# A change to a kernel

A Trainium2 kernel in Tile for eight cores. Each change is traced through the code before it is run; then its result is given, and at the end why.

## The inputs

The reference program's inputs, by name, type and shape, before any split over the cores:

~~~text
x: bfloat16 [8, 512, 32, 32]
L0_conv_Wq: bfloat16 [512, 512]
L0_conv_bq: bfloat16 [512]
L0_conv_Wk: bfloat16 [512, 512]
L0_conv_bk: bfloat16 [512]
L0_conv_Wv: bfloat16 [512, 512]
L0_conv_bv: bfloat16 [512]
L0_conv_Wp: bfloat16 [512, 512]
L0_conv_bp: bfloat16 [512]
L1_conv_g_w: bfloat16 [256, 512]
L1_conv_g_b: bfloat16 [256]
L1_conv_theta_w: bfloat16 [256, 512]
L1_conv_theta_b: bfloat16 [256]
L1_conv_phi_w: bfloat16 [256, 512]
L1_conv_phi_b: bfloat16 [256]
L1_conv_W_w: bfloat16 [512, 256]
L1_conv_W_b: bfloat16 [512]
L1_conv_gamma: bfloat16 [512]
L1_conv_beta: bfloat16 [512]
~~~

## The kernel

This version passes the check below.

~~~python
from contextlib import ExitStack
import concourse.bass as bass
import concourse.tile as tile
from concourse import mybir
from concourse.libnrt import (
    PhysicalAddress,
    get_dma_mask_from_physical,
    logical_to_physical_core_id,
)
from concourse.masks import make_identity
BF = mybir.dt.bfloat16
F32 = mybir.dt.float32
ALU = mybir.AluOpType
ACTF = mybir.ActivationFunctionType
AX = mybir.AxisListType
PE = mybir.EngineType.PE
DVE = mybir.EngineType.DVE
ACT = mybir.EngineType.Activation
POOL = mybir.EngineType.Pool
P = 128
NB = 8
C = 512
N = 1024
HALF = 512
EPS = 1e-5
RZ_LO = 1e30
RZ_HI = 1e20
M_ALL = NB * N
WARM = 8
def input_shard_spec():
    return {"x": (("core_a", "core_b", "hbm"), None, None, None)}
def kernel(tc, ins, outs):
    nc = tc.nc
    with ExitStack() as ctx:
        _emit(ctx, tc, nc, ins, outs[0])
def _emit(ctx, tc, nc, ins, out):
    cp = ctx.enter_context(tc.tile_pool(name="consts", bufs=1))
    wk = ctx.enter_context(tc.tile_pool(name="work", bufs=2))
    psM = ctx.enter_context(tc.tile_pool(name="psM", bufs=2, space=bass.MemoryType.PSUM))
    psS_ctx = tc.tile_pool(name="psS", bufs=3, space=bass.MemoryType.PSUM)
    psS = psS_ctx.__enter__()
    late_pool = []
    pid = nc.partition_id()
    xin = ins["x"][:].rearrange("b (k p) h w -> p (b k) (h w)", p=P)
    x = cp.tile([P, 4, N], BF, name="x")
    wkT = cp.tile([P, 4, C], BF, name="wkT")
    wqT = cp.tile([P, 4, C], BF, name="wqT")
    wvT = cp.tile([P, 4, C], BF, name="wvT")
    wpT = cp.tile([P, 4, C], BF, name="wpT")
    tpwT = cp.tile([P, 4, C], BF, name="tpwT")
    gwT = cp.tile([P, 4, 256], BF, name="gwT")
    wwT = cp.tile([P, 2, C], BF, name="wwT")
    gwN = cp.tile([P, 2, C], BF, name="gwN")
    def wload(dst, src, lo, hi, base=0):
        nc.sync.dma_start_transpose(out=dst[:, :, base + lo:base + hi], in_=src[lo:hi, :])
    def col(name, key, k, eng):
        t = cp.tile([P, k], BF, name=name + "_b")
        eng.dma_start(out=t[:], in_=ins[key][:].rearrange("(k p) -> p k", p=P))
        return t
    warm = cp.tile([P, HALF], BF, name="warm")
    nc.vector.memset(warm[:], 0.0)
    wload(wkT, ins["L0_conv_Wk"], 0, 128)
    def xload(eng, k, hh):
        eng.dma_start(out=x[:, k:k + 2, hh * HALF:(hh + 1) * HALF], in_=xin[:, k:k + 2, hh * HALF:(hh + 1) * HALF])
    for k, hh in ((0, 0), (2, 0), (0, 1)):
        xload(nc.scalar, k, hh)
    wload(wqT, ins["L0_conv_Wq"], 0, 128)
    xload(nc.sync, 2, 1)
    bv = cp.tile([P, C], BF, name="bv")
    nc.scalar.dma_start(out=bv[:], in_=ins["L0_conv_bv"][:].unsqueeze(0).broadcast_to([P, C]))
    wload(wvT, ins["L0_conv_Wv"], 0, 256)
    wload(wkT, ins["L0_conv_Wk"], 128, 256)
    wload(wqT, ins["L0_conv_Wq"], 128, 256)
    wload(wkT, ins["L0_conv_Wk"], 256, 512)
    wload(wqT, ins["L0_conv_Wq"], 256, 512)
    wload(wvT, ins["L0_conv_Wv"], 256, 512)
    wload(wpT, ins["L0_conv_Wp"], 0, 512)
    wload(tpwT, ins["L1_conv_theta_w"], 0, 256)
    wload(tpwT, ins["L1_conv_phi_w"], 0, 256, base=256)
    wload(gwT, ins["L1_conv_g_w"], 0, 256)
    wload(wwT, ins["L1_conv_W_w"], 0, 512)
    nc.sync.dma_start(out=gwN[:], in_=ins["L1_conv_g_w"][:].rearrange("(k p) c -> p k c", p=P))
    ident = cp.tile([P, P], BF, name="ident")
    make_identity(nc, ident[:])
    bk_b = col("bk", "L0_conv_bk", 4, nc.gpsimd)
    bq_b = col("bq", "L0_conv_bq", 4, nc.gpsimd)
    ones = cp.tile([P, P], BF, name="ones")
    nc.gpsimd.memset(ones[:], 1.0)
    mhalf = cp.tile([P, 1], F32, name="mhalf")
    nc.gpsimd.memset(mhalf[:], -0.5)
    late = [("bp", "L0_conv_bp", 4), ("gb", "L1_conv_g_b", 2), ("wb", "L1_conv_W_b", 4),
            ("gamma", "L1_conv_gamma", 4), ("beta", "L1_conv_beta", 4)]
    late_b = [col(n, k, w, nc.sync) for n, k, w in late]
    tpb = cp.tile([P, C], BF, name="tpb")
    nc.sync.dma_start(out=tpb[:, 0:256], in_=ins["L1_conv_theta_b"][:].unsqueeze(0).broadcast_to([P, 256]))
    nc.sync.dma_start(out=tpb[:, 256:512], in_=ins["L1_conv_phi_b"][:].unsqueeze(0).broadcast_to([P, 256]))
    def cast(name, t):
        f = cp.tile([P, t.shape[1]], F32, name=name)
        nc.vector.tensor_copy(f[:], t[:])
        return f
    K = [cp.tile([P, N], BF, name=f"K{p}") for p in range(4)]
    V = cp.tile([P, 8, 8, 66], BF, name="V")
    nc.gpsimd.memset(V[:, :, :, 64:65], 1.0)
    oT = cp.tile([P, 4, 8, P], BF, name="oT")
    O = [cp.tile([P, 4, HALF], BF, name=f"O{h}") for h in range(2)]
    x1 = [cp.tile([P, 4, HALF], BF, name=f"x1_{h}") for h in range(2)]
    tp = [cp.tile([P, C], BF, name=f"tp{i}") for i in range(8)]
    g = [cp.tile([P, 2, HALF], BF, name=f"g{h}") for h in range(2)]
    rz = cp.tile([P, 8, 8], F32, name="rz")
    z = [cp.tile([P, N], BF, name=f"z{j}") for j in range(4)]
    st = [cp.tile([P, 2, 2], F32, name=f"st{j}") for j in range(4)]
    zall = [cp.tile([P, 7, N], BF, name=f"zall{j}") for j in range(4)]
    stall = [cp.tile([P, 8, 2, 2], F32, name=f"stall{j}") for j in range(4)]
    Q = {}
    E = {}
    AVs = {}
    def mtile():
        return psM.tile([P, 512], F32, name="pm", tag="pm")
    def bank():
        return psS.tile([P, 2, 512], F32, name="s", tag="s")
    turn = [0]
    def tbank():
        turn[0] += 1
        if late_pool and turn[0] % 4:
            return late_pool[0].tile([P, 512], F32, name="t", tag="t", bufs=6)
        return mtile()
    def acc(pm, ops, lo=0, hi=None):
        n = len(ops)
        for k in range(lo, n if hi is None else hi):
            nc.tensor.matmul(pm, lhsT=ops[k][0], rhs=ops[k][1], start=k == 0, stop=k == n - 1)
    def kops(p, h):
        return [(wkT[:, k, p * P:(p + 1) * P], x[:, k, h * HALF:(h + 1) * HALF]) for k in range(4)]
    def e_K(pm, p, h):
        nc.vector.tensor_scalar(out=K[p][:, h * HALF:(h + 1) * HALF], in0=pm,
                                scalar1=bk[:, p:p + 1], scalar2=None, op0=ALU.add)
    def u_K(p, h):
        pm = mtile()
        acc(pm[:], kops(p, h))
        e_K(pm[:], p, h)
    def qops(p, h):
        return [(wqT[:, k, p * P:(p + 1) * P], x[:, k, h * HALF:(h + 1) * HALF]) for k in range(4)]
    def e_Q(pm, p, h):
        Q[(p, h)] = q = wk.tile([P, HALF], BF, name="Q", tag="Q", bufs=3)
        nc.vector.tensor_scalar(out=q[:], in0=pm, scalar1=bq[:, p:p + 1], scalar2=None, op0=ALU.add)
    def u_Q(p, h):
        pm = mtile()
        acc(pm[:], qops(p, h))
        e_Q(pm[:], p, h)
    def vstep(pm, mb, c):
        acc(pm, [(x[:, k, mb * P:(mb + 1) * P], wvT[:, k, c * 256:(c + 1) * 256]) for k in range(4)])
    def e_V(pm, mb, c):
        nc.vector.tensor_tensor(
            out=V[:, mb:mb + 2, 4 * c:4 * c + 4, 0:64], in0=pm.rearrange("p (m h d) -> p m h d", m=2, d=64),
            in1=bv[:, c * 256:(c + 1) * 256].rearrange("p (h d) -> p h d", d=64).unsqueeze(1).broadcast_to([P, 2, 4, 64]),
            op=ALU.add)
    def new_E(p, h):
        E[(p, h)] = wk.tile([P, 8, 2, HALF], BF, name="E", tag="E", bufs=2)
    def qk(p, h, m):
        if m == 0:
            new_E(p, h)
        s = bank()
        q = Q[(p, h)]
        for j in range(2):
            nc.tensor.matmul(s[:, j, :], lhsT=K[p][64 * j:64 * j + 64, m * P:(m + 1) * P],
                             rhs=q[64 * j:64 * j + 64, :], start=True, stop=True)
        return s
    def ex(s, p, h, m):
        nc.scalar.activation(out=E[(p, h)][:, m, :, :], in_=s[:], func=ACTF.Exp, scale=0.125)
    def avv(pm):
        return pm[:, 0:260].rearrange("p (b d) -> p b d", d=65)
    def m_AV(pm, p, h, j, nbs):
        e = E[(p, h)]
        for nb in nbs:
            acc(avv(pm)[:, nb, :], [(e[:, m, j, nb * P:(nb + 1) * P], V[:, m, 2 * p + j, 0:65]) for m in range(8)])
    def e_AV(pm, p, h, j):
        hd = 2 * p + j
        r = rz[:, hd, 4 * h:4 * h + 4]
        nc.vector.reciprocal(out=r, in_=avv(pm)[:, :, 64])
        nc.vector.tensor_tensor(out=oT[:, p, 4 * h:4 * h + 4, j * 64:j * 64 + 64], in0=avv(pm)[:, :, 0:64],
                                in1=r.unsqueeze(2).broadcast_to([P, 4, 64]), op=ALU.mult)
    def u_AV(p, h, j):
        pm = tbank()
        m_AV(pm, p, h, j, range(4))
        e_AV(pm, p, h, j)
    def u_D(p, h):
        nc.sync.dma_start_transpose(out=O[h][:, p, :].rearrange("c (b n) -> c b n", n=P),
                                    in_=oT[:, p, 4 * h:4 * h + 4, :].rearrange("n b c -> n (b c)"))
    def u_T(p, h):
        pm = tbank().bitcast(BF)
        for nb in range(4):
            nc.tensor.transpose(pm[:, nb * P:(nb + 1) * P], oT[:, p, 4 * h + nb, :], ident[:])
        nc.vector.tensor_copy(O[h][:, p, :], pm[:, 0:512])
    def pops(oc, h):
        return [(wpT[:, k, oc * P:(oc + 1) * P], O[h][:, k, :]) for k in range(4)]
    def e_P(pm, oc, h):
        nc.vector.scalar_tensor_tensor(out=x1[h][:, oc, :], in0=pm, scalar=bp[:, oc:oc + 1],
                                       in1=x[:, oc, h * HALF:(h + 1) * HALF], op0=ALU.add, op1=ALU.add)
    def u_P(oc, h):
        pm = tbank()
        acc(pm[:], pops(oc, h))
        e_P(pm[:], oc, h)
    def tops(i):
        h, nb = divmod(i, 4)
        return [(x1[h][:, k, nb * P:(nb + 1) * P], tpwT[:, k, :]) for k in range(4)]
    def e_TP(pm, i):
        nc.vector.tensor_tensor(out=tp[i][:], in0=pm, in1=tpb[:], op=ALU.add)
    def u_TP(i):
        pm = tbank()
        acc(pm[:], tops(i))
        e_TP(pm[:], i)
    def gops(gc, h):
        return [(gwT[:, k, gc * P:(gc + 1) * P], x1[h][:, k, :]) for k in range(4)]
    def e_G(pm, gc, h, act):
        if act:
            nc.scalar.activation(out=g[h][:, gc, :], in_=pm, func=ACTF.Identity, bias=gb[:, gc:gc + 1])
        else:
            nc.vector.tensor_scalar(out=g[h][:, gc, :], in0=pm, scalar1=gb[:, gc:gc + 1], scalar2=None, op0=ALU.add)
    def u_G(gc, h, act=False):
        pm = tbank()
        acc(pm[:], gops(gc, h))
        e_G(pm[:], gc, h, act)
    f = cp.tile([P, 2, 256], BF, name="f")
    okt = cp.tile([P, 64], F32, name="okt")
    cnt = cp.tile([P, 1], F32, name="cnt")
    badp = cp.tile([P, 1], BF, name="badp")
    badc = cp.tile([P, 1], F32, name="badc")
    badall = cp.tile([P, NB], F32, name="badall")
    flag = cp.tile([P, 1], mybir.dt.int32, name="flag")
    a2 = cp.tile([P, 2, C], BF, name="a2")
    A0 = cp.tile([P, 4, P], BF, name="A0")
    wb0 = cp.tile([P, 1], F32, name="wb0")
    def fops(cc):
        return [(tp[i][:, cc * P:(cc + 1) * P], tp[i][:, 256:512]) for i in range(8)]
    def e_f(pm, cc):
        if cc == 0:
            nc.vector.tensor_scalar(out=f[:, cc, :], in0=pm, scalar1=1.0 / N, scalar2=None, op0=ALU.mult)
        else:
            nc.scalar.activation(out=f[:, cc, :], in_=pm, func=ACTF.Copy, scale=1.0 / N)
    def aops(dc, lo, hi):
        return [(f[:, cc, dc * P:(dc + 1) * P], wwT[:, cc, lo:hi]) for cc in range(2)]
    def e_a2(pm, dc, lo, hi):
        if dc == 0:
            nc.vector.tensor_copy(a2[:, dc, lo:hi], pm)
        else:
            nc.scalar.copy(out=a2[:, dc, lo:hi], in_=pm)
    def slow_attention():
        for h in range(2):
            for p in range(4):
                if h == 0:
                    u_K(p, 0)
                    u_K(p, 1)
                u_Q(p, h)
                new_E(p, h)
                q, e = Q[(p, h)], E[(p, h)]
                nc.vector.tensor_scalar(out=q[:], in0=q[:], scalar1=0.125, scalar2=None, op0=ALU.mult)
                for j in range(2):
                    lo, hi = 64 * j, 64 * j + 64
                    for nb in range(4):
                        s = [tbank() for _ in range(2)]
                        nm = wk.tile([P, 2], F32, name="nm", tag="nm")
                        for c in range(2):
                            nc.tensor.matmul(s[c][:], lhsT=q[lo:hi, nb * P:(nb + 1) * P],
                                             rhs=K[p][lo:hi, c * HALF:(c + 1) * HALF], start=True, stop=True)
                            nc.vector.tensor_reduce(out=nm[:, c:c + 1], in_=s[c][:], axis=AX.X, op=ALU.max, negate=True)
                        nc.vector.tensor_tensor(out=nm[:, 0:1], in0=nm[:, 0:1], in1=nm[:, 1:2], op=ALU.min)
                        en = z[nb]
                        for c in range(2):
                            nc.scalar.activation(out=en[:, c * HALF:(c + 1) * HALF], in_=s[c][:], func=ACTF.Exp,
                                                 bias=nm[:, 0:1])
                        pt = tbank().bitcast(BF)
                        for m in range(8):
                            nc.tensor.transpose(pt[:, m * P:(m + 1) * P], en[:, m * P:(m + 1) * P], ident[:])
                        nc.scalar.copy(out=e[:, :, j, nb * P:(nb + 1) * P],
                                       in_=pt[:, 0:1024].rearrange("p (m n) -> p m n", n=P))
                u_AV(p, h, 0)
                u_AV(p, h, 1)
                u_T(p, h)
    def part(opsf, ids, hi):
        pms = []
        for i in ids:
            o = opsf(i)
            pm = tbank()[:, 0:o[0][1].shape[-1]]
            acc(pm, o, 0, hi)
            pms.append(pm)
        return pms
    def rest(opsf, evac, ids, pms, lo):
        for pm, i in zip(pms, ids):
            acc(pm, opsf(i), lo)
            evac(pm, i)
    zpm = []
    def flag_check():
        rzf = rz[:].rearrange("p a b -> p (a b)")
        nc.vector.tensor_scalar(out=okt[:], in0=rzf, scalar1=RZ_LO, scalar2=None, op0=ALU.is_ge)
        nc.vector.scalar_tensor_tensor(out=okt[:], in0=rzf, scalar=RZ_HI, in1=okt[:], op0=ALU.is_le, op1=ALU.mult,
                                       accum_out=cnt[:])
        nc.vector.tensor_scalar(out=badp[:], in0=cnt[:], scalar1=64.0, scalar2=None, op0=ALU.is_lt)
    def flag_sum():
        pm = tbank()
        nc.tensor.matmul(pm[:, 0:1], lhsT=ones[:], rhs=badp[:], start=True, stop=True)
        nc.vector.tensor_copy(badc[:], pm[:, 0:1])
    def tail(first):
        p1, eP1 = (lambda oc: pops(oc, 1)), (lambda pm, oc: e_P(pm, oc, 1))
        if first:
            pa = part(p1, (0, 1), 3)
            u_T(3, 1)
            flag_check()
            pa += part(p1, (2, 3), 3)
            rest(p1, eP1, range(4), pa, 3)
        else:
            for oc in range(4):
                for h in range(2):
                    u_P(oc, h)
            for i in range(4):
                u_TP(i)
        pa = part(tops, (4, 5), 3)
        rest(tops, e_TP, (4, 5), pa, 3)
        u_TP(6)
        u_TP(7)
        if first:
            flag_sum()
        for cc in range(2):
            pm = part(fops, (cc,), 8)[0]
            e_f(pm, cc)
        zpm[:] = [tbank() for _ in range(2)]
        for h in range(2):
            nc.tensor.matmul(zpm[h][:], lhsT=ident[:], rhs=x1[h][:, 0, :], start=True, stop=False)
        for dc in range(2):
            pm = part(lambda d: aops(d, 0, P), (dc,), 2)[0]
            e_a2(pm, dc, 0, P)
        gpm = tbank()
        acc(gpm[:], gops(0, 0), 0, 2)
        for i in range(2):
            pm = tbank()
            for k in range(2):
                acc(pm[:, k * P:(k + 1) * P],
                    [(gwN[:, dc, (2 * i + k) * P:(2 * i + k + 1) * P], a2[:, dc, 0:P]) for dc in range(2)])
            src = pm[:, 0:2 * P].rearrange("p (k c) -> p k c", k=2)
            if i == 0:
                nc.vector.tensor_copy(A0[:, 0:2, :], src)
            else:
                nc.scalar.copy(out=A0[:, 2:4, :], in_=src)
        pm = tbank()
        acc(pm[:, 0:1], [(a2[:, dc, 0:P], late_b[1][:, dc:dc + 1]) for dc in range(2)])
        nc.vector.tensor_tensor(out=wb0[:], in0=pm[:, 0:1], in1=wb[:, 0:1], op=ALU.add)
        acc(gpm[:], gops(0, 0), 2)
        e_G(gpm[:], 0, 0, True)
    def a2_rest():
        for dc in range(2):
            pm = tbank()[:, 0:C - P]
            acc(pm, aops(dc, P, C))
            e_a2(pm, dc, P, C)
    def zstage(js):
        for j in js:
            if j == 1:
                a2_rest()
                u_G(1, 0, act=True)
                u_G(0, 1, act=True)
                u_G(1, 1, act=True)
            if j == 0:
                pms, bias = zpm, wb0[:]
            else:
                pms, bias = [tbank() for _ in range(2)], wb[:, j:j + 1]
                for h in range(2):
                    nc.tensor.matmul(pms[h][:], lhsT=ident[:], rhs=x1[h][:, j, :], start=True, stop=False)
            for h in range(2):
                pm = pms[h][:]
                if j == 0:
                    ops = [(A0[:, k, :], x1[h][:, k, :]) for k in range(4)]
                else:
                    ops = [(a2[:, dc, j * P:(j + 1) * P], g[h][:, dc, :]) for dc in range(2)]
                for i, (l, r) in enumerate(ops):
                    nc.tensor.matmul(pm, lhsT=l, rhs=r, start=False, stop=i == len(ops) - 1)
                zs = z[j][:, h * HALF:(h + 1) * HALF]
                sq = wk.tile([P, HALF], BF, name="sq", tag="sq")
                if j == 0 and h == 1:
                    nc.vector.tensor_scalar(out=zs, in0=pm, scalar1=bias, scalar2=0.0, op0=ALU.add,
                                            op1=ALU.add, accum_out=st[j][:, 0, h:h + 1])
                    nc.vector.scalar_tensor_tensor(out=sq[:], in0=zs, scalar=1.0, in1=zs, op0=ALU.mult, op1=ALU.mult,
                                                   accum_out=st[j][:, 1, h:h + 1])
                else:
                    nc.scalar.activation(out=zs, in_=pm, func=ACTF.Identity, bias=bias,
                                         accum_out=st[j][:, 0, h:h + 1])
                    nc.scalar.activation(out=sq[:], in_=pm, func=ACTF.Square, bias=bias,
                                         accum_out=st[j][:, 1, h:h + 1])
    def split(ops, evac, cost):
        box = []
        def one():
            box.append(mtile())
            acc(box[0][:, 0:ops()[0][1].shape[-1]], ops(), 0, 2)
        def two():
            o = ops()
            pm = box[0][:, 0:o[0][1].shape[-1]]
            acc(pm, o, 2)
            evac(pm)
        return [(cost / 2, one), (cost / 2, two)]
    def av1(p, h, j, last):
        box = []
        def one():
            box.append(mtile())
            m_AV(box[0], p, h, j, (0, 1))
        def two():
            m_AV(box[0], p, h, j, (2, 3))
            e_AV(box[0], p, h, j)
            if last:
                u_D(p, h)
        return [(0.58, one), (0.58, two)]
    def av_(p, h):
        return av1(p, h, 0, False) + av1(p, h, 1, True)
    def Us(ops, evac):
        return split(ops, evac, 1.05)
    def UK_(p, h):
        return Us(lambda: kops(p, h), lambda pm: e_K(pm, p, h))
    def UQ_(p, h):
        return Us(lambda: qops(p, h), lambda pm: e_Q(pm, p, h))
    def UP(oc, h):
        return Us(lambda: pops(oc, h), lambda pm: e_P(pm, oc, h))
    def UTP(i):
        return Us(lambda: tops(i), lambda pm: e_TP(pm, i))
    def UV(mb, c):
        box = []
        def one():
            box.append(mtile())
            vstep(box[0][:, 0:256], mb, c)
        def two():
            vstep(box[0][:, 256:512], mb + 1, c)
            e_V(box[0][:], mb, c)
        return [(0.53, one), (0.53, two)]
    VA = [UV(mb, 0) for mb in (0, 2, 4, 6)]
    VB = [UV(mb, 1) for mb in (0, 2, 4, 6)]
    memo = {}
    def once(fn):
        def get(*a):
            if (fn, a) not in memo:
                memo[(fn, a)] = fn(*a)
            return memo[(fn, a)]
        return get
    av, UK, UQ = once(av_), once(UK_), once(UQ_)
    fill = {
        0: UK(1, 0) + UK(1, 1) + UQ(1, 0) + VA[0] + VA[1] + VA[2] + VA[3],
        1: UK(2, 0) + UK(2, 1) + UQ(2, 0) + VB[0] + av(0, 0),
        2: UK(3, 0) + UK(3, 1) + UQ(3, 0) + VB[1] + VB[2] + av(1, 0),
        3: VB[3] + UQ(0, 1) + av(2, 0),
        4: UQ(1, 1) + av(3, 0) + UQ(2, 1),
        5: UQ(3, 1) + av(0, 1) + UP(0, 0) + UP(1, 0),
        6: UP(2, 0) + UP(3, 0) + av(1, 1) + UTP(0) + UTP(1),
        7: UTP(2) + av(2, 1),
    }
    units = []
    for kk in range(8):
        total = sum(c for c, _ in fill[kk])
        at = 0.0
        for c, u in fill[kk]:
            at += c
            units.append((8 * kk + 8.0 * at / total - 0.01, u))
    units += [(64, lambda: u_TP(3))]
    with tc.manual_schedule(engines={PE, DVE, ACT}):
        wps = bank()
        for i in range(WARM):
            nc.tensor.matmul(wps[:, i % 2, :], lhsT=warm[:, 0:P], rhs=warm[:], start=True, stop=True)
        bk = cast("bk", bk_b)
        bq = cast("bq", bq_b)
        u_K(0, 0)
        u_Q(0, 0)
        u_K(0, 1)
        done = 0
        cast_late = False
        for t0 in range(0, 64, 3):
            ts = [(t // 8 % 4, t // 32, t % 8) for t in range(t0, min(t0 + 3, 64))]
            ss = [qk(*t) for t in ts]
            for s, t in zip(ss, ts):
                ex(s, *t)
            if t0 >= 15 and not cast_late:
                cast_late = True
                bp, gb, wb, gamma, beta = [cast(n, t) for (n, _, _), t in zip(late, late_b)]
                nc.vector.tensor_scalar(out=gamma[:], in0=gamma[:], scalar1=float(M_ALL) ** 0.5, scalar2=None,
                                        op0=ALU.mult)
            while done < len(units) and units[done][0] <= min(t0 + 3, 64):
                units[done][1]()
                done += 1
        psS_ctx.__exit__(None, None, None)
        late_pool.append(ctx.enter_context(tc.tile_pool(name="psT", bufs=1, space=bass.MemoryType.PSUM)))
        u_AV(3, 1, 0)
        u_AV(3, 1, 1)
        tail(True)
        zstage((0, 1, 2, 3))
    gate = cp.tile([P, 3], BF, name="gate")
    nc.gpsimd.tensor_copy(gate[:], O[1][:, 0:3, HALF - 1])
    near = (1, 2, 3)
    engines = {}
    p0 = logical_to_physical_core_id(0, 0)
    for r in range(1, NB):
        engines[r] = get_dma_mask_from_physical(logical_to_physical_core_id(r, 0), p0).bit_count()
    def exchange(first):
        shared = [t[:] for t in zall] + [t[:, 0:7] for t in stall] + ([badall[:]] if first else [])
        with tc.collective(replica_groups=[list(range(NB))], shared_outs=shared, sems=14 if first else 13) as cc:
            s_st, s_a, s_b, s_loc = cc.sems[0:4], cc.sems[4:8], cc.sems[8:12], cc.sems[12]
            if first:
                cc.remote_dma_broadcast_einops(badall[:].unsqueeze(2), badc[:], remote_sem=cc.sems[13],
                                               repeat="R p f -> S p R f")
            for arm in tc.SwitchCoreId([POOL], n=128):
                me = int(arm) % 128
                r = arm.logical % 8
                dst = logical_to_physical_core_id(arm.logical - r, arm.node_id_4)
                pa = PhysicalAddress.from_phys(dst, node_id=arm.node_id_4)
                if r == 0:
                    cc.wait_entry_barrier(synchronizes=shared)
                    continue
                mask = get_dma_mask_from_physical(me, dst)
                to = dict(pid=pa.pnc, routing_id=pa.rid, dma_engine_mask=mask, local_sem=s_loc)
                for j in range(4):
                    cc.remote_dma(stall[j][:, r - 1], st[j][:], remote_sem=s_st[j], **to)
                    cc.remote_dma(zall[j][:, r - 1, :], z[j][:], remote_sem=(s_a if r in near else s_b)[j], **to)
                cc.wait_inc(s_loc, 8 * mask.bit_count(), acquire_for_writing=[t[:] for t in st + z],
                            block_collective=True)
            n_st = sum(engines.values())
            n_a = sum(engines[r] for r in near)
            n_b = n_st - n_a
            if first:
                cc.wait_inc(cc.sems[13], 16, acquire=[badall[:]])
                nc.vector.tensor_reduce(out=flag[:], in_=badall[:], axis=AX.X, op=ALU.max)
            with tc.If(pid == 0):
                ov = out[:].rearrange("b (k p) h w -> k p b (h w)", p=P)
                with tc.manual_schedule(engines={DVE, POOL}):
                    for j in range(4):
                        nc.vector.tensor_copy(stall[j][:, 7], st[j][:])
                        cc.wait_inc(s_st[j], n_st, acquire=[stall[j][:, 0:7]])
                        tot = wk.tile([P, 2], F32, name="tot", tag="tot")
                        nc.vector.tensor_reduce(out=tot[:], in_=stall[j][:].rearrange("p r s h -> p s r h"),
                                                axis=AX.XY, op=ALU.add)
                        var = wk.tile([P, 1], F32, name="var", tag="var")
                        nc.vector.scalar_tensor_tensor(out=var[:], in0=tot[:, 0:1], scalar=1.0 / M_ALL, in1=tot[:, 0:1],
                                                       op0=ALU.mult, op1=ALU.mult)
                        nc.vector.scalar_tensor_tensor(out=var[:], in0=tot[:, 1:2], scalar=M_ALL * EPS, in1=var[:],
                                                       op0=ALU.add, op1=ALU.subtract)
                        rstd = wk.tile([P, 1], F32, name="rstd", tag="rstd")
                        nc.gpsimd.tensor_tensor(out=rstd[:], in0=var[:], in1=mhalf[:], op=ALU.pow)
                        mg = wk.tile([P, 1], F32, name="mg", tag="mg")
                        nc.vector.scalar_tensor_tensor(out=mg[:], in0=tot[:, 0:1], scalar=1.0 / M_ALL,
                                                       in1=gamma[:, j:j + 1], op0=ALU.mult, op1=ALU.mult)
                        sc = wk.tile([P, 2], F32, name="sc", tag="sc")
                        nc.vector.tensor_tensor(out=sc[:, 0:1], in0=rstd[:], in1=gamma[:, j:j + 1], op=ALU.mult)
                        nc.vector.scalar_tensor_tensor(out=sc[:, 1:2], in0=rstd[:], scalar=mg[:],
                                                       in1=beta[:, j:j + 1], op0=ALU.mult, op1=ALU.subtract)
                        for b in range(NB):
                            if b == 1:
                                cc.wait_inc(s_a[j], n_a, acquire=[zall[j][:, 0:3, :]])
                            if b == 4:
                                cc.wait_inc(s_b[j], n_b, acquire=[zall[j][:, 3:7, :]])
                            src = z[j][:] if b == 0 else zall[j][:, b - 1, :]
                            dst = K[j][:] if b == 0 else src
                            w = HALF if j == 0 and b == 0 else N
                            for lo in range(0, N, w):
                                nc.vector.tensor_scalar(out=dst[:, lo:lo + w], in0=src[:, lo:lo + w], scalar1=sc[:, 0:1],
                                                        scalar2=sc[:, 1:2], op0=ALU.mult, op1=ALU.subtract)
                                (nc.sync if first else nc.gpsimd).dma_start(out=ov[j, :, b, lo:lo + w],
                                                                            in_=dst[:, lo:lo + w])
    exchange(True)
    bad = nc.values_load(flag[0:1, 0:1], engines=[PE, DVE, ACT, POOL])
    with tc.If(bad):
        with tc.manual_schedule(engines={PE, DVE, ACT}):
            slow_attention()
            tail(False)
            zstage((0, 1, 2, 3))
        exchange(False)
~~~

## The check

Each version is built for the chip and then run in the instruction-level simulator with its race detector on. The run must end, and the outputs must be finite and agree with the reference within bounds. A version can fail by a data race, a semaphore race, a deadlock, NaN or inf, wrong values, a read of memory that it has not written, or a refusal by the build. The simulator fills memory that was never written with NaN and refuses most reads of bytes that still belong to an earlier tile. Tile gives a tile its slot at its first write; tiles of one tag take their slots in the order in which the code first writes them, while other ready work may be reordered; a deadlock over slots is found when the kernel is built. The race detector takes semaphore waits and drains, with what follows from them, as order. Queue order serves between TensorE's matmuls and transposes, except in the row-tile case below; on another engine it does not order a compute instruction's write after an earlier compute instruction's read, whatever the distance. It also counts as data races, when nothing orders them, two engines on one PSUM bank and 32-partition quadrant, reads included; two matmuls from different row tiles of one tiling mode into one bank and quadrant; and two Pool instructions in which different Q7 cores both read or both write the same 16 partitions, the cores being counted from each operand's start partition. A wait on an engine's compute instruction covers its earlier compute instructions. Most reads of SBUF or PSUM bytes last written under another tensor's name are refused, padding included.

## Change 1, to the kernel above

~~~diff
--- before.py
+++ after.py
@@ -48,7 +48,6 @@
     wvT = cp.tile([P, 4, C], BF, name="wvT")
     wpT = cp.tile([P, 4, C], BF, name="wpT")
     tpwT = cp.tile([P, 4, C], BF, name="tpwT")
-    gwT = cp.tile([P, 4, 256], BF, name="gwT")
     wwT = cp.tile([P, 2, C], BF, name="wwT")
     gwN = cp.tile([P, 2, C], BF, name="gwN")
     def wload(dst, src, lo, hi, base=0):
@@ -77,7 +76,6 @@
     wload(wpT, ins["L0_conv_Wp"], 0, 512)
     wload(tpwT, ins["L1_conv_theta_w"], 0, 256)
     wload(tpwT, ins["L1_conv_phi_w"], 0, 256, base=256)
-    wload(gwT, ins["L1_conv_g_w"], 0, 256)
     wload(wwT, ins["L1_conv_W_w"], 0, 512)
     nc.sync.dma_start(out=gwN[:], in_=ins["L1_conv_g_w"][:].rearrange("(k p) c -> p k c", p=P))
     ident = cp.tile([P, P], BF, name="ident")
@@ -105,12 +103,11 @@
     O = [cp.tile([P, 4, HALF], BF, name=f"O{h}") for h in range(2)]
     x1 = [cp.tile([P, 4, HALF], BF, name=f"x1_{h}") for h in range(2)]
     tp = [cp.tile([P, C], BF, name=f"tp{i}") for i in range(8)]
-    g = [cp.tile([P, 2, HALF], BF, name=f"g{h}") for h in range(2)]
     rz = cp.tile([P, 8, 8], F32, name="rz")
     z = [cp.tile([P, N], BF, name=f"z{j}") for j in range(4)]
-    st = [cp.tile([P, 2, 2], F32, name=f"st{j}") for j in range(4)]
+    st = [cp.tile([P, 12 if j == 0 else 4], F32, name=f"st{j}") for j in range(4)]
     zall = [cp.tile([P, 7, N], BF, name=f"zall{j}") for j in range(4)]
-    stall = [cp.tile([P, 8, 2, 2], F32, name=f"stall{j}") for j in range(4)]
+    stall = [cp.tile([P, 8, 12 if j == 0 else 4], F32, name=f"stall{j}") for j in range(4)]
     Q = {}
     E = {}
     AVs = {}
@@ -118,12 +115,16 @@
         return psM.tile([P, 512], F32, name="pm", tag="pm")
     def bank():
         return psS.tile([P, 2, 512], F32, name="s", tag="s")
-    turn = [0]
-    def tbank():
+    turn, wide = [0], [True]
+    def tbank(seq=None):
+        if not late_pool:
+            return mtile()
         turn[0] += 1
-        if late_pool and turn[0] % 4:
-            return late_pool[0].tile([P, 512], F32, name="t", tag="t", bufs=6)
-        return mtile()
+        seq = seq or ("zt,t,zt,pm" if wide[0] else "t,pm").split(",")
+        tag = seq[turn[0] % len(seq)]
+        if tag == "pm":
+            return mtile()
+        return late_pool[0].tile([P, 512], F32, name=tag, tag=tag, bufs=4 if tag == "zt" else 2)
     def acc(pm, ops, lo=0, hi=None):
         n = len(ops)
         for k in range(lo, n if hi is None else hi):
@@ -208,17 +209,6 @@
         pm = tbank()
         acc(pm[:], tops(i))
         e_TP(pm[:], i)
-    def gops(gc, h):
-        return [(gwT[:, k, gc * P:(gc + 1) * P], x1[h][:, k, :]) for k in range(4)]
-    def e_G(pm, gc, h, act):
-        if act:
-            nc.scalar.activation(out=g[h][:, gc, :], in_=pm, func=ACTF.Identity, bias=gb[:, gc:gc + 1])
-        else:
-            nc.vector.tensor_scalar(out=g[h][:, gc, :], in0=pm, scalar1=gb[:, gc:gc + 1], scalar2=None, op0=ALU.add)
-    def u_G(gc, h, act=False):
-        pm = tbank()
-        acc(pm[:], gops(gc, h))
-        e_G(pm[:], gc, h, act)
     f = cp.tile([P, 2, 256], BF, name="f")
     okt = cp.tile([P, 64], F32, name="okt")
     cnt = cp.tile([P, 1], F32, name="cnt")
@@ -227,8 +217,8 @@
     badall = cp.tile([P, NB], F32, name="badall")
     flag = cp.tile([P, 1], mybir.dt.int32, name="flag")
     a2 = cp.tile([P, 2, C], BF, name="a2")
-    A0 = cp.tile([P, 4, P], BF, name="A0")
-    wb0 = cp.tile([P, 1], F32, name="wb0")
+    A = [cp.tile([P, 4, P], BF, name=f"A{j}") for j in range(4)]
+    wbz = cp.tile([P, 4], F32, name="wbz")
     def fops(cc):
         return [(tp[i][:, cc * P:(cc + 1) * P], tp[i][:, 256:512]) for i in range(8)]
     def e_f(pm, cc):
@@ -287,7 +277,7 @@
         for pm, i in zip(pms, ids):
             acc(pm, opsf(i), lo)
             evac(pm, i)
-    zpm = []
+    zpm = {}
     def flag_check():
         rzf = rz[:].rearrange("p a b -> p (a b)")
         nc.vector.tensor_scalar(out=okt[:], in0=rzf, scalar1=RZ_LO, scalar2=None, op0=ALU.is_ge)
@@ -321,67 +311,66 @@
         for cc in range(2):
             pm = part(fops, (cc,), 8)[0]
             e_f(pm, cc)
-        zpm[:] = [tbank() for _ in range(2)]
+        wide[0] = False
+        ident_z(0)
+        a2_part(0, P)
+        ident_z(1)
+        A_part(0)
+        a2_part(P, 2 * P)
+        z_part(0)
+        A_part(1)
+        a2_part(2 * P, C)
+        z_part(1)
+        A_part(2)
+        ident_z(2)
+        A_part(3)
+        ident_z(3)
+        z_part(2)
+        z_part(3)
+        wide[0] = True
+    def ident_z(j):
+        zpm[j] = [tbank(["zt"]) for _ in range(2)]
         for h in range(2):
-            nc.tensor.matmul(zpm[h][:], lhsT=ident[:], rhs=x1[h][:, 0, :], start=True, stop=False)
+            nc.tensor.matmul(zpm[j][h][:], lhsT=ident[:], rhs=x1[h][:, j, :], start=True, stop=False)
+    def a2_part(lo, hi):
         for dc in range(2):
-            pm = part(lambda d: aops(d, 0, P), (dc,), 2)[0]
-            e_a2(pm, dc, 0, P)
-        gpm = tbank()
-        acc(gpm[:], gops(0, 0), 0, 2)
+            pm = tbank()[:, 0:hi - lo]
+            acc(pm, aops(dc, lo, hi))
+            e_a2(pm, dc, lo, hi)
+    def A_part(j):
+        js = slice(j * P, (j + 1) * P)
         for i in range(2):
             pm = tbank()
             for k in range(2):
                 acc(pm[:, k * P:(k + 1) * P],
-                    [(gwN[:, dc, (2 * i + k) * P:(2 * i + k + 1) * P], a2[:, dc, 0:P]) for dc in range(2)])
+                    [(gwN[:, dc, (2 * i + k) * P:(2 * i + k + 1) * P], a2[:, dc, js]) for dc in range(2)])
             src = pm[:, 0:2 * P].rearrange("p (k c) -> p k c", k=2)
-            if i == 0:
-                nc.vector.tensor_copy(A0[:, 0:2, :], src)
-            else:
-                nc.scalar.copy(out=A0[:, 2:4, :], in_=src)
-        pm = tbank()
-        acc(pm[:, 0:1], [(a2[:, dc, 0:P], late_b[1][:, dc:dc + 1]) for dc in range(2)])
-        nc.vector.tensor_tensor(out=wb0[:], in0=pm[:, 0:1], in1=wb[:, 0:1], op=ALU.add)
-        acc(gpm[:], gops(0, 0), 2)
-        e_G(gpm[:], 0, 0, True)
-    def a2_rest():
-        for dc in range(2):
-            pm = tbank()[:, 0:C - P]
-            acc(pm, aops(dc, P, C))
-            e_a2(pm, dc, P, C)
-    def zstage(js):
-        for j in js:
-            if j == 1:
-                a2_rest()
-                u_G(1, 0, act=True)
-                u_G(0, 1, act=True)
-                u_G(1, 1, act=True)
+            if i == 0 and j < 3:
+                nc.vector.tensor_copy(A[j][:, 0:2, :], src)
+                continue
+            if i == 1:
+                acc(pm[:, 2 * P:2 * P + 1], [(a2[:, dc, js], late_b[1][:, dc:dc + 1]) for dc in range(2)])
+            nc.scalar.copy(out=A[j][:, 2 * i:2 * i + 2, :], in_=src)
+            if i == 1:
+                nc.scalar.activation(out=wbz[:, j:j + 1], in_=pm[:, 2 * P:2 * P + 1], func=ACTF.Identity,
+                                     bias=wb[:, j:j + 1])
+    def z_part(j):
+        bias = wbz[:, j:j + 1]
+        for h in range(2):
+            pm = zpm[j][h][:]
+            for k in range(4):
+                nc.tensor.matmul(pm, lhsT=A[j][:, k, :], rhs=x1[h][:, k, :], start=False, stop=k == 3)
+            zs = z[j][:, h * HALF:(h + 1) * HALF]
             if j == 0:
-                pms, bias = zpm, wb0[:]
-            else:
-                pms, bias = [tbank() for _ in range(2)], wb[:, j:j + 1]
-                for h in range(2):
-                    nc.tensor.matmul(pms[h][:], lhsT=ident[:], rhs=x1[h][:, j, :], start=True, stop=False)
-            for h in range(2):
-                pm = pms[h][:]
-                if j == 0:
-                    ops = [(A0[:, k, :], x1[h][:, k, :]) for k in range(4)]
-                else:
-                    ops = [(a2[:, dc, j * P:(j + 1) * P], g[h][:, dc, :]) for dc in range(2)]
-                for i, (l, r) in enumerate(ops):
-                    nc.tensor.matmul(pm, lhsT=l, rhs=r, start=False, stop=i == len(ops) - 1)
-                zs = z[j][:, h * HALF:(h + 1) * HALF]
-                sq = wk.tile([P, HALF], BF, name="sq", tag="sq")
-                if j == 0 and h == 1:
-                    nc.vector.tensor_scalar(out=zs, in0=pm, scalar1=bias, scalar2=0.0, op0=ALU.add,
-                                            op1=ALU.add, accum_out=st[j][:, 0, h:h + 1])
-                    nc.vector.scalar_tensor_tensor(out=sq[:], in0=zs, scalar=1.0, in1=zs, op0=ALU.mult, op1=ALU.mult,
-                                                   accum_out=st[j][:, 1, h:h + 1])
-                else:
-                    nc.scalar.activation(out=zs, in_=pm, func=ACTF.Identity, bias=bias,
-                                         accum_out=st[j][:, 0, h:h + 1])
-                    nc.scalar.activation(out=sq[:], in_=pm, func=ACTF.Square, bias=bias,
-                                         accum_out=st[j][:, 1, h:h + 1])
+                nc.vector.bn_stats(out=st[0][:, 6 * h:6 * h + 6], in_=pm)
+                nc.scalar.activation(out=zs, in_=pm, func=ACTF.Identity, bias=bias)
+                continue
+            sq = wk.tile([P, HALF], BF, name="sq", tag="sq")
+            nc.scalar.activation(out=zs, in_=pm, func=ACTF.Identity, bias=bias, accum_out=st[j][:, h:h + 1])
+            nc.scalar.activation(out=sq[:], in_=pm, func=ACTF.Square, bias=bias, accum_out=st[j][:, 2 + h:3 + h])
+        if j == 0:
+            means = st[0][:].rearrange("p (g s) -> p g s", s=3)[:, :, 1]
+            nc.vector.tensor_scalar(out=means, in0=means, scalar1=bias, scalar2=None, op0=ALU.add)
     def split(ops, evac, cost):
         box = []
         def one():
@@ -472,7 +461,7 @@
             if t0 >= 15 and not cast_late:
                 cast_late = True
                 bp, gb, wb, gamma, beta = [cast(n, t) for (n, _, _), t in zip(late, late_b)]
-                nc.vector.tensor_scalar(out=gamma[:], in0=gamma[:], scalar1=float(M_ALL) ** 0.5, scalar2=None,
+                nc.vector.tensor_scalar(out=gamma[:, 1:4], in0=gamma[:, 1:4], scalar1=float(M_ALL) ** 0.5, scalar2=None,
                                         op0=ALU.mult)
             while done < len(units) and units[done][0] <= min(t0 + 3, 64):
                 units[done][1]()
@@ -482,7 +471,6 @@
         u_AV(3, 1, 0)
         u_AV(3, 1, 1)
         tail(True)
-        zstage((0, 1, 2, 3))
     gate = cp.tile([P, 3], BF, name="gate")
     nc.gpsimd.tensor_copy(gate[:], O[1][:, 0:3, HALF - 1])
     near = (1, 2, 3)
@@ -523,19 +511,28 @@
                 with tc.manual_schedule(engines={DVE, POOL}):
                     for j in range(4):
                         nc.vector.tensor_copy(stall[j][:, 7], st[j][:])
+                        if j == 0:
+                            m2 = stall[0][:, 7, 2:3]
+                            nc.vector.tensor_scalar(out=m2, in0=m2, scalar1=M_ALL * EPS, scalar2=None, op0=ALU.add)
                         cc.wait_inc(s_st[j], n_st, acquire=[stall[j][:, 0:7]])
                         tot = wk.tile([P, 2], F32, name="tot", tag="tot")
-                        nc.vector.tensor_reduce(out=tot[:], in_=stall[j][:].rearrange("p r s h -> p s r h"),
-                                                axis=AX.XY, op=ALU.add)
-                        var = wk.tile([P, 1], F32, name="var", tag="var")
-                        nc.vector.scalar_tensor_tensor(out=var[:], in0=tot[:, 0:1], scalar=1.0 / M_ALL, in1=tot[:, 0:1],
-                                                       op0=ALU.mult, op1=ALU.mult)
-                        nc.vector.scalar_tensor_tensor(out=var[:], in0=tot[:, 1:2], scalar=M_ALL * EPS, in1=var[:],
-                                                       op0=ALU.add, op1=ALU.subtract)
                         rstd = wk.tile([P, 1], F32, name="rstd", tag="rstd")
-                        nc.gpsimd.tensor_tensor(out=rstd[:], in0=var[:], in1=mhalf[:], op=ALU.pow)
+                        if j == 0:
+                            nc.vector.bn_aggr(out=tot[:], in_=stall[j][:].rearrange("p r s -> p (r s)"))
+                            mean, var = 1.0, tot[:, 1:2]
+                        else:
+                            nc.vector.tensor_reduce(out=tot[:], in_=stall[j][:].rearrange("p r (s h) -> p s r h", h=2),
+                                                    axis=AX.XY, op=ALU.add)
+                            mean = 1.0 / M_ALL
+                            v = wk.tile([P, 1], F32, name="var", tag="var")
+                            nc.vector.scalar_tensor_tensor(out=v[:], in0=tot[:, 0:1], scalar=1.0 / M_ALL,
+                                                           in1=tot[:, 0:1], op0=ALU.mult, op1=ALU.mult)
+                            nc.vector.scalar_tensor_tensor(out=v[:], in0=tot[:, 1:2], scalar=M_ALL * EPS, in1=v[:],
+                                                           op0=ALU.add, op1=ALU.subtract)
+                            var = v[:]
+                        nc.gpsimd.tensor_tensor(out=rstd[:], in0=var, in1=mhalf[:], op=ALU.pow)
                         mg = wk.tile([P, 1], F32, name="mg", tag="mg")
-                        nc.vector.scalar_tensor_tensor(out=mg[:], in0=tot[:, 0:1], scalar=1.0 / M_ALL,
+                        nc.vector.scalar_tensor_tensor(out=mg[:], in0=tot[:, 0:1], scalar=mean,
                                                        in1=gamma[:, j:j + 1], op0=ALU.mult, op1=ALU.mult)
                         sc = wk.tile([P, 2], F32, name="sc", tag="sc")
                         nc.vector.tensor_tensor(out=sc[:, 0:1], in0=rstd[:], in1=gamma[:, j:j + 1], op=ALU.mult)
@@ -560,5 +557,4 @@
         with tc.manual_schedule(engines={PE, DVE, ACT}):
             slow_attention()
             tail(False)
-            zstage((0, 1, 2, 3))
         exchange(False)
~~~

### Trace

1. The hunks, in order.
- `gwT` (2 KiB a partition), its transposing load, `g` (two tiles of 2 KiB), `gops`, `e_G` and `u_G` go.
- `st[0]` becomes [P,12] and `stall[0]` [P,8,12]. For j = 1..3 they become [P,4] and [P,8,4].
- `tbank` takes a tag sequence. The late pool gets tags `zt` (4 bufs) and `t` (2 bufs) in place of `t` with 6.
- `A0` and `wb0` become `A[0..3]` and `wbz` [P,4].
- `tail` ends in an interleaving of `ident_z`, `a2_part`, `A_part` and `z_part`; `zstage` goes.
- j = 0 statistics come from `bn_stats` on VectorE, with a bias added to the means.
- `gamma` is scaled only in columns 1:4.
- `exchange` uses `bn_aggr` for j = 0 and adds `M_ALL * EPS` to one M2 slot.

2. Leftover uses of the removed names. `gops`, `u_G`, `gwT`, `g`, `A0`, `wb0`, `a2_rest` and `zstage` have no printed use left. `gb` is still cast but unread, which is only an idle write. The bf16 bias `late_b[1]` feeds `A_part`. SBUF loses 6 KiB and gains 3 KiB for `A` plus a few hundred bytes, so space closes.

3. PSUM capacity. While `psS` lives it has 3 × 2 banks beside `psM`'s 2, total 8. After its exit, `zt` 4 + `t` 2 + `pm` 2 = 8 banks. It fits.

4. Do the tag rotations ever ask for more slots than exist? Before the late pool, `tbank` returns `mtile()` and leaves `turn` at 0; `u_TP(3)` runs at unit time 64, inside the loop. In wide mode the index is `turn % 4` into zt,t,zt,pm. The two `u_AV` take t(1), zt(2). `part(p1,(0,1),3)` takes pm(3), zt(4). `u_T` takes t(5). `part(p1,(2,3),3)` takes zt(6), pm(7). The held set is pm, zt, zt, pm, within limits. Then zt(8), t(9) for `tops` 4 and 5; zt(10), pm(11) for `u_TP`; zt(12) for `flag_sum`; t(13), zt(14) for `fops`. Each is evacuated before the next need that would exhaust its tag.

5. Narrow mode. `ident_z(0)` takes zt at turns 15, 16, `a2_part(0,P)` takes pm(17), t(18), `ident_z(1)` takes zt(19), (20). All four `zt` slots now hold open accumulations. Could PE block on a fifth? Until `ident_z(2)`, every other request uses "t,pm". `ident_z(2)` follows `z_part(0)` in PE order, whose final matmuls and evacuations release two slots; `ident_z(3)` follows `z_part(1)`. The evacuations wait only on earlier work. No cycle forms. `ident_z` calls `tile()` twice and then writes h = 0 before h = 1, so first-write order agrees.

6. The slow path starts with `wide[0] = True` restored. `slow_attention` holds two `s` tiles and one `pt`, drawn from zt,t,zt,pm; no tag needs more than two at once. `u_K` and `u_Q` still take `pm`, released at once. It closes.

7. Accumulation bits. Each `zpm[j][h]` has its own bank: `start=True` on identity, then four matmuls with `start=False`. Nothing else starts a group in those banks meanwhile. In `A_part` with i = 1, three groups share one bank: columns 0:128, 128:256 and 256:257. Each finishes before the next `start`. The Trainium skill's PSUM page says a first matmul clears bits of the whole bank and leaves the data, so finished sums survive.

8. Two engines on one bank. In `z_part(0)`, `bn_stats` (VectorE) and `activation` (ScalarE) both read `zpm[0][h]`. Reads against reads count as collisions. Both accesses go through one PSUM tile, and Tile serialises same-bank accesses of two engines within a tensor. In `A_part`, the i = 1 bank is read by ScalarE alone. It closes on the bank tracking.

9. Legality and written bytes of new operands. `bn_stats` takes one PSUM tensor of 512 fp32 columns, all written by full [128,512] matmuls, and writes six fp32 words to SBUF: h = 0 fills 0:6, h = 1 fills 6:12. `wbz[:, j]` is written in `A_part(j)`, before `z_part(j)` in program order. `A[3]` is evacuated by ScalarE in both halves; `A[0..2]` by VectorE for k = 0,1 and ScalarE for k = 2,3. All four k blocks exist before `z_part`. `a2` columns 0:128, 128:256 and 256:512 precede `A_part(0)`, `(1)` and `(2)`, `(3)` respectively.

10. Is the algebra right? `A[j]` sums over dc of `gwN` transposed times `a2`, with the old `A0` formula at column block js. `wbz` is a2ᵀ·g_b + W_b, as `wb0` was. So j = 1..3 replace W·f·(g·x1 + gb) by the combined matrix, differing only by bf16 rounding.

11. The j = 0 statistics. The text uses groups of three: count, mean, count × variance, for two interleaved halves of 256 columns. The Trainium skill does not give this layout; the code's s = 3 with index 1 as mean and index 2 as M2 matches the known instruction form. Bias shifts means only, and `means` selects indices 1, 4, 7, 10. In `exchange`, 8 ranks × 4 groups × 256 = 8192 = `M_ALL`. Adding `M_ALL * EPS` to index 2 of slot 7 raises the aggregate variance by exactly EPS. Then `rstd` = (var + eps)^-0.5, with unscaled `gamma[:, 0]`, `mean = 1.0` and `tot[:,0:1]` the mean. `sc` and `mg` agree.

12. For j ≥ 1: columns 0,1 hold sums and 2,3 squares. `"p r (s h) -> p s r h"` reduces to [sum, sumsq]. `v` = M(var + eps), `gamma` still carries √M, and the mean factor is 1/M. Right.

13. Are the remote writes affected? `stall[j][:, r - 1]` and `st[j][:]` match at [P,12] or [P,4]. DMA counts stay at 8 per sender, so the `wait_inc` numbers hold. The m2 update touches slot 7 alone, outside the shared `t[:, 0:7]`, and `bn_aggr` follows the wait acquiring 0:7. The means update precedes the collective's reading of `st[0]` through Tile's dependence. `exchange(False)` recopies `st[0]` into slot 7 before adding EPS again, so EPS is not doubled.

14. VectorE and Pool neighbours. Pool's `pow` reads `tot[:,1:2]` after `bn_aggr` writes it; `mg` reads column 0. `tot` has two bufs and its reuse waits for Pool's read through Tile. In-place `means` and `m2` writes are single instructions behind tracked producers.

15. Weighing. No step left a fault. The riskiest new access is the pair of readers on `zpm[0][h]`, closed by Tile's same-bank ordering; next is the statistics layout, consistent with `s=3` and the count 8192. The forecast is that the version passes, with a small residual risk in the `bn_stats`/`bn_aggr` conventions.

Verdict before the run: it passes the check (chance of passing: 86 in 100).

### Result

The version passed the check.

## Why change 1 passed

A near version deadlocked:

~~~text
concourse.bass_interp.DeadlockException: Deadlock detected!
Tile pm_1421 (needed by I-1422, InstMatmult from kernel.py::127) is waiting for a slot of tag 'pm' (without tag= or offset=, a tile's tag is its name) of pool 'psM' (bufs=2); all of that tag's slots are held by pm_1390, pm_1402.
If the tiles on a line above must be live at the same time, raise bufs= for their tag or give some of them another tag.
Core 0, ins I-1423, InstMatmult from kernel.py::127 deadlocked waiting for instruction I-1422, InstMatmult from kernel.py::127 to start in instruction I-1423
[cut]
~~~

From that version to this one:

~~~diff
--- before.py
+++ after.py
@@ -116,10 +116,14 @@
     def bank():
         return psS.tile([P, 2, 512], F32, name="s", tag="s")
-    turn = [0]
-    def tbank():
+    turn, wide = [0], [True]
+    def tbank(seq=None):
+        if not late_pool:
+            return mtile()
         turn[0] += 1
-        if late_pool and turn[0] % 4:
-            return late_pool[0].tile([P, 512], F32, name="t", tag="t", bufs=6)
-        return mtile()
+        seq = seq or ("zt,t,zt,pm" if wide[0] else "t,pm").split(",")
+        tag = seq[turn[0] % len(seq)]
+        if tag == "pm":
+            return mtile()
+        return late_pool[0].tile([P, 512], F32, name=tag, tag=tag, bufs=4 if tag == "zt" else 2)
     def acc(pm, ops, lo=0, hi=None):
         n = len(ops)
@@ -308,4 +312,5 @@
             pm = part(fops, (cc,), 8)[0]
             e_f(pm, cc)
+        wide[0] = False
         ident_z(0)
         a2_part(0, P)
@@ -323,6 +328,7 @@
         z_part(2)
         z_part(3)
+        wide[0] = True
     def ident_z(j):
-        zpm[j] = [tbank() for _ in range(2)]
+        zpm[j] = [tbank(["zt"]) for _ in range(2)]
         for h in range(2):
             nc.tensor.matmul(zpm[j][h][:], lhsT=ident[:], rhs=x1[h][:, j, :], start=True, stop=False)
~~~

The place most likely to break is the span in which `ident_z(0)` and `ident_z(1)` hold four open accumulators while `a2_part` and `A_part` keep asking for banks.

The near version sent every fourth `tbank()` request to `pm` and counted from before the late pool. `u_TP(3)` was request 1, so `ident_z(0)` made requests 16 and 17 and `ident_z(1)` 20 and 21. Requests 16 and 20 were `pm`, taking both slots. After `A_part(0)` (22, 23), the first request of `a2_part(P, 2 * P)` was 24, again `pm`. The slots are freed only by the evacuations in `z_part`, which stands later in TensorE's order. The ids agree: with ids counted through tiles and instructions, `pm_1390` and `pm_1402` are twelve apart, as are `zpm[0][0]` and `zpm[1][0]`, and `pm_1421` with I-1422 falls on that first `a2_part` request.

The passing version gives `ident_z` `tbank(["zt"])` with four slots, and `wide[0] = False` confines the other requests to `t,pm`, where no tile's evacuation waits for a `z_part` that stands after its request. The deciding rule, from the code's `bufs` and the message, is that a tag's slots must not all be held by tiles whose release waits for work behind the request in the same engine's order.

On a chip. No chip run of this version is shown, and a pass in the simulator leaves that open.

The trace in hindsight. Step 5 decided it: it counted the four `zt` slots full after requests 15, 16, 19 and 20, and saw that nothing asks for `zt` again before `z_part(0)` frees two. Step 4's turn numbers, recounted, agree with the code.



Step 11 rested on a guess, "the known instruction form", for the layout of `bn_stats`. The pass shows, for the simulator, that this use of the layout gives outputs within the bounds; it does not show which columns form each half, since any equal split gives the same aggregate. The pass also settles there the paired readers of step 8. A deadlock over slots is found when the kernel is built, so the build settles the slot rotation of step 6; whether the slow path ran, and so whether its values are right, is not shown.

To carry over. When tiles that stay open across other work share a rotating set of PSUM tags, count the requests in order and check that no later request lands on a tag whose slots are all held until work behind it on the same engine.
